# A change to a kernel

A Trainium2 kernel in raw Bass. Each change is traced through the code before it is run; then its result is given, and at the end why.

## The inputs

From the reference program:

~~~python
kernel_name = 'mk_flamingo_gated_d1_seqx_r8_34ac9a'
~~~

The reference program's inputs, by name, type and shape:

~~~text
x: float32 [16, 128, 256]
ctx_2048: float32 [16, 128, 256]
g_xattn: float32 [1]
g_ffn: float32 [1]
L0_xattn_ssm_kernel: float32 [16, 256]
L0_xattn_D: float32 [16]
L0_ffn_w_norm: float32 [256]
L0_ffn_w_router: float32 [256, 32]
L0_ffn_w_gate: float32 [32, 256, 176]
L0_ffn_w_up: float32 [32, 256, 176]
L0_ffn_w_down: float32 [32, 176, 256]
L0_ffn_sw_gate: float32 [256, 704]
L0_ffn_sw_up: float32 [256, 704]
L0_ffn_sw_down: float32 [704, 256]
L0_ffn_w_shared_gate: float32 [256, 1]
~~~

## The kernel

This version passes the check below. Parts that the changes do not touch are left out, as marked.

~~~python
from contextlib import ExitStack
# ... lines 2 to 7 stand in the diff
ACT = mybir.ActivationFunctionType
AX = mybir.AxisListType
P = 128
B, S, L = 16, 128, 256
HD = 8
H = S // HD
G, GB = 4, 4
NP_ = H // 2
E, K, F = 32, 4, 176
# ... lines 17 to 28 stand in the diff
LN_EPS, RMS_EPS = 1e-5, 1e-6
def flamingo_block(nc, x, ctx_in, g_xattn, g_ffn, ssm_kernel, ssm_D, w_norm, w_router, w_gate, w_up,
                   w_down, sw_gate, sw_up, sw_down, w_shared_gate, out):
    scratch_k = nc.dram_tensor("kernel_padded", [H, KPAD], F32).ap()
    buf = nc.dram_tensor("dispatched", [E * CAP, ROW], F32).ap()
    accs = [nc.dram_tensor(f"expert_sum{i}", [ACCR, L], F32).ap() for i in range(2)]
    with ExitStack() as stack:
        def sb(name, shape, dt=F32):
            return stack.enter_context(nc.sbuf_tensor(name, shape, dt))
        def ps(name, shape):
            return stack.enter_context(nc.psum_tensor(name, shape, F32))
# ... lines 40 to 70 stand in the diff
        tri = sb("tri", [P, P], BF16)
        ones = sb("ones", [P, P], BF16)
# ... lines 73 to 79 stand in the diff
        neg_half = sb("neg_half", [P, B])
        zrow = sb("zrow", [P, ROW])
        st6 = sb("st6", [P, B, 6])
        mvq = sb("mvq", [P, B, 2])
        vq = sb("vq", [P, B])
        rq = sb("rq", [P, B])
# ... lines 86 to 102 left out
        M = sb("M", [P, GB, E], BF16)
        carry = sb("carry", [P, E])
        rk = sb("rk", [P, GB, E])
        ge = sb("ge", [P, GB, E])
# ... lines 107 to 119 stand in the diff
        pd = ps("pd", [P, 2, L])
        pm = ps("pm", [P, 512])
# ... lines 122 to 132 stand in the diff
        ctx_sem = [sem(f"ctx_in{i}") for i in range(GB)]
        hankel_sem = [sem(f"hankel_in{i}") for i in range(HPARTS)]
        disp_sem = s["dispatched"]
        w_sem = [sem(f"w_in{i}") for i in range(U)]
# ... lines 137 to 144 left out
        def s_done(n):
            return n + 2
        def s_free(n):
            return n + 1
        def added(k):
            return 16 * k + 16
        block = stack.enter_context(nc.Block())
# ... lines 152 to 158 stand in the diff
                             x[GB * g:GB * g + GB].rearrange("b s l -> s b l")).then_inc(x_sem[g], 16)
            load_x(0)
# ... lines 161 to 167 stand in the diff
                h0, hn = i * H // HPARTS, H // HPARTS
                sp.dma_start(hankel[:, h0:h0 + hn, :],
                             bass.AP(scratch_k.tensor, scratch_k.offset + h0 * KPAD, [[1, P], [KPAD, hn], [1, L]])
                             ).then_inc(hankel_sem[i], 16)
            load_x(2)
# ... lines 173 to 189 stand in the diff
                sp.dma_start(a.rearrange("(n p) l -> p n l", p=P),
                             zrow[:, 0:L].rearrange("p (o r) -> p o r", o=1).broadcast_to([P, ACCR // P, L])).then_inc(s["acc_init"], 16)
            def weights(e, slot):
                sp.dma_start(wgu[:, slot, :, 0:F], w_gate[bass.ds(e, 1)].rearrange("o (p c) f -> p (o c) f", c=2)).then_inc(w_sem[slot], 16)
                sp.dma_start(wgu[:, slot, :, F:2 * F], w_up[bass.ds(e, 1)].rearrange("o (p c) f -> p (o c) f", c=2)).then_inc(w_sem[slot], 16)
                sp.dma_start(wd[0:FC, slot, :, :], w_down[bass.ds(e, 1)].rearrange("o (p c) f -> p (o c) f", c=2)).then_inc(w_sem[slot], 16)
            sp.wait_ge(s["conv_done"], NP_ * G)
            sp.wait_ge(s["o_ready"], NP_ * G)
            for e in range(U):
                weights(e, e)
            sp.wait_ge(disp_sem, 16 * GB * K * G)
            for e in range(U):
                sp.dma_start(xe[:, e, :], buf[e * CAP:(e + 1) * CAP, :]).then_inc(xe_sem[e], 16)
            with sp.Fori(1, E // U) as i:
                for u in range(U):
                    sp.wait_ge(s["e_y"], done(U * i + (u - U)))
                    weights(i * U + u, u)
                    sp.wait_ge(s["e_yout"], done(U * i + (u - U)))
                    sp.dma_start(xe[:, u, :], buf[bass.ds((i * U + u) * CAP, CAP), :]).then_inc(xe_sem[u], 16)
            sp.wait_ge(add_sem[0], added(E // 2 - 1))
            sp.wait_ge(add_sem[1], added(E // 2 - 1))
            for g in range(G):
                for i in range(2):
                    sp.dma_start(arena[:, (2 * g + i) * GB * L:(2 * g + i + 1) * GB * L].rearrange("p (b l) -> p b l", l=L),
                                 accs[i][g * GB * P:(g + 1) * GB * P, :].rearrange("(b p) l -> p b l", p=P)).then_inc(facc[g], 16)
            for g in range(G):
                sp.wait_ge(s["fin_add"], g + 1)
                sp.dma_start(out[GB * g:GB * g + GB].rearrange("b s l -> s b l"), x_sb[:, GB * g:GB * g + GB, :]).then_inc(s["out_done"], 16)
            sp.wait_ge(s["out_done"], 16 * G)
        @block.gpsimd
        def _(pool):
            step = [0]
            def link(ins):
# ... lines 223 to 237 stand in the diff
                pool.tensor_tensor(dst_, src_, neg_half[:, 0:n], ALU.pow).then_inc(sem_, 1)
            pool.memset(flip[:], 0.0).then_inc(s["pool_step"], 1)
            step[0] += 1
            pool.wait_ge(s["pool_step"], step[0])
# ... lines 242 to 248 left out
            link(pool.iota(ide[:, 0:1], pattern=[[0, 1]], base=B * S, channel_multiplier=1))
            link(pool.tensor_copy(zrow[:, ROW - 1:ROW], ide[:, 0:1]))
# ... lines 251 to 254 left out
            link(pool.iota(iota_e[:], pattern=[[1, E]], base=0, channel_multiplier=0, allow_small_or_imprecise_dtypes=True))
            link(pool.iota(slot0[:], pattern=[[CAP, E]], base=0, channel_multiplier=0, allow_small_or_imprecise_dtypes=True))
            link(pool.iota(tok[:], pattern=[[S, B]], base=0, channel_multiplier=1, allow_small_or_imprecise_dtypes=True))
            link(pool.memset(carry[:], 0.0))
# ... lines 259 to 265 stand in the diff
                    ins = pool.tensor_tensor(o[:, :, blk], i0, i1, ALU.mult)
                ins.then_inc(s["kv_ready"], 1)
            query_scales(1)
            pool.wait_ge(s["k_evac"], GB)
            for p in range(NP_):
# ... lines 271 to 273 left out
            def send(g):
                pool.wait_ge(s["dst_ready"], g + 1)
                pool.wait_ge(s["rows_ready"], g + 1)
                pool.sem_inc(s["send_open"], 1)
                for b in range(GB):
                    for k in range(K):
                        pool.indirect_dma_start(buf, bass.IndirectOffsetOnAxis(ap=dsu[:, b * K + k:b * K + k + 1], axis=0),
                                                rows[:, b, :], None, bounds_check=last_slot, oob_is_err=False
# ... lines 282 to 286 left out
                rsqrt(r2[:], v2[:], s["powed"], GB)
            def next_products(g):
                for p in range(NP_):
                    pool.wait_ge(s["conv_done"], NP_ * g + p + 1)
# ... lines 291 to 297 stand in the diff
                send(g - 1)
                next_products(g)
                scales(g)
            send(G - 2)
            scales(G - 1)
            send(G - 1)
            pool.wait_ge(s["acc_init"], 32)
            def add(i, u, first):
                pool.wait_ge(s["e_yout"], done(U * i + u))
                if not first:
                    pool.wait_ge(add_sem[u % 2], added(U // 2 * i + (u // 2 - 1)))
                pool.sem_inc(s["send_open"], 1)
                pool.indirect_dma_start(accs[u % 2], bass.IndirectOffsetOnAxis(ap=ide[:, u:u + 1], axis=0),
                                        ye[:, u, :], None, compute_op=ALU.add, bounds_check=last_row
                                        ).then_inc(add_sem[u % 2], 16)
            for u in range(U):
                add(0, u, u < 2)
            with pool.Fori(1, E // U) as i:
                for u in range(U):
                    add(i, u, False)
        @block.scalar
        def _(act_e):
            def evac_inputs(t):
                g, b = t // GB, t % GB
                act_e.wait_ge(s["tr1_done"], t + 1)
                act_e.activation(kT[:, g].rearrange("m p (c b h) i -> m c p b (h i)", c=2, b=GB)[:, :, :, b],
                                 tbank[b][:, 0:2 * P].rearrange("m (c p r) -> m c p r", c=2, p=NP_), ACT.Copy
                                 ).then_inc(s["k_evac"], 1)
                act_e.activation(qT[:, g].rearrange("m p (h c b) i -> m c (p h) b i", c=2, b=GB)[:, :, :, b],
                                 tbank[b][:, 2 * P:4 * P].rearrange("m (c h i) -> m c h i", c=2, i=HD), ACT.Copy
                                 ).then_inc(s["q_evac"], 1)
            for t in range(GB):
                evac_inputs(t)
            for n in range(8):
                act_e.wait_ge(s["flip_done"], n + 1)
# ... lines 333 to 349 stand in the diff
                act_e.wait_ge(s["base_coef"], g + 1)
                for b in range(GB):
                    xb = x_sb[:, bass.ds(g * GB + b, 1), :].rearrange("p o l -> p (o l)")
                    ins = act_e.activation(xb, xb, ACT.Identity, bias=bb[:, b:b + 1], scale=ba[:, b:b + 1])
                ins.then_inc(s["base_ready"], 1)
            def exps(g):
                act_e.wait_ge(s["topk_ready"], g + 1)
                for b in range(GB):
# ... lines 358 to 365 stand in the diff
            act_e.wait_ge(s["wn_in"], 16)
            xn_parts(0)
# ... lines 368 to 380 stand in the diff
                for c in range(2):
                    ins = act_e.activation(xeT[:, u % 2, c, :], Y[:, 2 + u % 2, c * P:(c + 1) * P], ACT.Copy,
                                           scale=wn[:, c:c + 1])
                ins.then_inc(s["e_xT"], 1)
            def e_step(i, u, last=False):
                if not last:
                    e_xT(U * i + (u + 1), u + 1)
                act_e.wait_ge(s["e_gu"], done(U * i + u))
                act_e.wait_ge(s["e_act"], free(U * i + u))
                act_e.activation(sge[:, u % 2, :], Y[:, u % 2, 0:F], ACT.Silu).then_inc(s["e_silu"], 1)
            act_e.sem_inc(s["e_xT"], CREDIT)
            e_xT(0, 0)
            with act_e.Fori(0, E // U - 1) as i:
# ... lines 394 to 398 left out
        def _(dve):
            def chain(base):
                n = [0]
                def link(ins):
                    n[0] += 1
                    ins.then_inc(s["dve_step"], 1)
                    dve.wait_ge(s["dve_step"], base + n[0])
                link.n = n
                return link
            def x_tile(g, b):
                return x_sb[:, bass.ds(g * GB + b, 1), :].rearrange("p o l -> p (o l)")
            for n in ("act_ready", "down_used"):
# ... lines 411 to 417 stand in the diff
                    ins = dve.bn_stats(st6[:, b, :], x_sb[:, b, :])
                link0(ins)
                for b in range(GB * g, GB * g + GB):
                    ins = dve.bn_aggr(mvq[:, b, :], st6[:, b, :])
                link0(ins)
                dve.tensor_scalar(vq[:, GB * g:GB * g + GB], mvq[:, GB * g:GB * g + GB, 1], LN_EPS, None, ALU.add
                                  ).then_inc(s["stats_ready"], 1)
            def query(t):
# ... lines 426 to 428 left out
                dve.tensor_scalar(q_st[:, t % GB, :], x_sb[:, t, :], mvq[:, t, 0:1], rq[:, t:t + 1],
                                  ALU.subtract, ALU.mult).then_inc(s["q_ready"], 1)
# ... lines 431 to 436 left out
            for g in range(2, G):
                q_stats(g)
            n0 = link0.n[0]
            def mult(g, p):
                if p >= 2 or not (isinstance(g, int) and g == 0):
                    dve.wait_ge(s["o_ready"], NP_ * g + (p - 1))
                dve.wait_ge(s["conv_done"], NP_ * g + p + 1)
                y = Y[:, 2 * (p % 2):2 * (p % 2) + 2, :].rearrange("l a (e n) -> l (a e) n", n=64)[:, :, 0:48]
                y = y.rearrange("l e (a r t) -> l e a r t", a=3, r=4)
                q = qT[:, bass.ds(g, 1), p].rearrange("l o e i -> l (o e) i")
                qs = [q[:, :, 4 * i:4 * i + 4] for i in range(2)]
                z = Z[:, p % 2]
                dve.tensor_tensor(z[:, :, 0:4, 0:4], y[:, :, 0],
                                  qs[0].rearrange("l e (r t) -> l e r t", r=1).broadcast_to([P, 16, 4, 4]), ALU.mult)
                dve.tensor_tensor(z[:, :, 4:8, 0:4].rearrange("l e t r -> l e r t"), y[:, :, 1],
                                  qs[0].rearrange("l e (r t) -> l e r t", t=1).broadcast_to([P, 16, 4, 4]), ALU.mult)
                dve.tensor_tensor(z[:, :, :, 4:8], y[:, :, 1:3].rearrange("l e a r t -> l e (a r) t"),
                                  qs[1].rearrange("l e (r t) -> l e r t", r=1).broadcast_to([P, 16, 8, 4]), ALU.mult
                                  ).then_inc(s["y_used"], 1)
            def reduce(g, p):
                dve.wait_ge(s["y_used"], NP_ * g + p + 1)
# ... lines 458 to 467 stand in the diff
                for b in range(2 * half, 2 * half + 2):
                    ins = dve.scalar_tensor_tensor(out=x_tile(gs, b), in0=pd[:, b % 2, :], scalar=sgf[:, b:b + 1],
                                                   in1=x_tile(gs, b), op0=ALU.mult, op1=ALU.add)
                ins.then_inc(s["down_used"], 1)
            NL = 26
            def tokens(g, shared):
                link = chain(n0 + NL * g)
                dve.wait_ge(s["oT_done"], g + 1)
                for b in range(GB):
                    ins = dve.scalar_tensor_tensor(out=x_tile(g, b), in0=Y0[:, b, :], scalar=tg[:, 0:1],
                                                   in1=x_tile(g, b), op0=ALU.mult, op1=ALU.add)
# ... lines 479 to 483 left out
                dve.sem_inc(s["wait_held"], 1)
                for b in range(GB):
                    ins = dve.bn_aggr(mv[:, b, :], st6[:, b, :])
# ... lines 487 to 493 stand in the diff
                dve.tensor_scalar(v2[:], v2[:], RMS_EPS, None, ALU.add).then_inc(s["var_ready"], 1)
                link(dve.tensor_scalar(ba[:], rstd[:], tg[:, 1:2], None, ALU.mult))
                link(dve.tensor_tensor(bb[:], ba[:], mv[:, :, 0], ALU.mult))
# ... lines 497 to 503 stand in the diff
                for b in range(GB):
                    ins = dve.tensor_scalar(rows[:, b, 0:L], x_tile(g, b), mv[:, b, 0:1], rr[:, b:b + 1],
                                            ALU.subtract, ALU.mult)
# ... lines 507 to 512 stand in the diff
                dve.wait_ge(s["lg_done"], g + 1)
                link(dve.tensor_copy(lg[:], pm[:].rearrange("p (b n) -> p b n", b=GB)[:, :, 0:NR]))
                dve.sem_inc(s["wait_held"], 1)
# ... lines 516 to 518 left out
                dve.tensor_scalar(nmx[:], mx[:, :, 0], -1.0, None, ALU.mult).then_inc(s["topk_ready"], 1)
# ... lines 520 to 526 left out
                with nc.allow_low_precision(reason="sums of zeros and at most one 1"):
                    dve.tensor_reduce(M[:], oh[:].rearrange("p b k e -> p b e k"), AX.X, ALU.add).then_inc(s["m_ready"], 1)
                dve.wait_ge(s["exp_done"], g + 1)
                link(dve.reciprocal(esum[:], esum[:]))
                link(dve.tensor_scalar(esum[:], esum[:], tg[:, 1:2], None, ALU.mult))
                for b in range(GB):
                    dve.tensor_scalar(rows[:, b, L:L + E], ex[:, b, :], esum[:, b:b + 1], None, ALU.mult)
                    ins = dve.tensor_copy(rows[:, b, L + E:ROW], tok[:, bass.ds(g * GB + b, 1)])
                ins.then_inc(s["rows_ready"], 1)
                link(dve.tensor_scalar(ez[:], ez[:], 1.0, None, ALU.add))
                link(dve.reciprocal(ez[:], ez[:]))
                link(dve.tensor_scalar(sgf[:], ez[:], tg[:, 1:2], None, ALU.mult))
                assert link.n[0] == NL - NS, link.n[0]
            NS = 6
            def slots(g):
                link = chain(n0 + NL * g + NL - NS)
                dve.wait_ge(s["rank_done"], g + 1)
                link(dve.tensor_tensor(rk[:], pm[:, 0:GB * E].rearrange("p (b e) -> p b e", b=GB),
                                       carry[:].rearrange("p (b e) -> p b e", b=1).broadcast_to([P, GB, E]), ALU.add))
                dve.tensor_tensor(carry[:], carry[:], pm[:, GB * E:(GB + 1) * E], ALU.add)
                link(dve.tensor_scalar(ge[:], rk[:], float(CAP), FAR, ALU.is_ge, ALU.mult))
                link(dve.tensor_tensor(rk[:], rk[:], slot0[:].rearrange("p (b e) -> p b e", b=1).broadcast_to([P, GB, E]), ALU.add))
                link(dve.tensor_tensor(rk[:], rk[:], ge[:], ALU.add))
                link(dve.tensor_tensor(pk[:], oh[:], rk[:].rearrange("p b (k e) -> p b k e", k=1).broadcast_to([P, GB, K, E]), ALU.mult))
                link(dve.tensor_reduce(dst[:], pk[:], AX.X, ALU.add))
                dve.tensor_copy(dsu[:], dst[:].rearrange("p b k -> p (b k)")).then_inc(s["dst_ready"], 1)
# ... lines 553 to 555 left out
            for p in range(NP_):
                mult(0, p)
                if p:
                    reduce(0, p - 1)
                for t in TILES_AT[p]:
                    if t + GB < B:
                        query(t + GB)
            reduce(0, NP_ - 1)
            dve.wait_ge(s["q_evac"], B)
            dve.wait_ge(s["tanh_done"], 1)
            tokens(0, False)
            with dve.Fori(1, G) as g:
                for p in range(NP_):
                    mult(g, p)
                    if p == 0:
# ... lines 571 to 585 stand in the diff
                dve.sem_inc(s[n], CREDIT)
            def e_act(e, u):
                dve.wait_ge(s["e_silu"], e + 1)
                dve.wait_ge(s["e_atr"], free(e))
                dve.tensor_tensor(ae[:, u % 2, :], sge[:, u % 2, :], Y[:, u % 2, F:2 * F], ALU.mult).then_inc(s["e_act"], 1)
            def e_aT(e, u):
                dve.wait_ge(s["e_atr"], done(e))
                dve.wait_ge(s["e_y"], free(e))
                dve.tensor_copy(aeT[:, u % 2], (pg, pu)[u % 2][0:FC, 0:2 * CAP].rearrange("f (c n) -> f c n", c=2)
                                ).then_inc(s["e_aT"], 1)
            def e_yout(i, u, first):
                e = U * i + u
                if not first:
                    dve.wait_ge(add_sem[u % 2], added(U // 2 * i + (u // 2 - U // 2)))
                dve.wait_ge(s["e_y"], done(e))
                dve.tensor_copy(ide[:, u:u + 1], xe[:, u, ROW - 1:ROW])
                dve.tensor_scalar(ye[:, u, :], (pd[:, 0, :], pm[:, 0:L])[u % 2], xe[:, u, bass.ds(e + L, 1)], None,
                                  ALU.mult).then_inc(s["e_yout"], 1)
            def e_step(i, u, first=False, last=False):
# ... lines 605 to 609 left out
                e_yout(i, u, first)
# ... lines 611 to 613 left out
            for u in range(U):
                e_step(0, u, first=True)
# ... lines 616 to 620 left out
            for g in range(G):
                dve.wait_ge(facc[g], 32)
                xs = x_sb[:, GB * g:GB * g + GB, :].rearrange("p b l -> p (b l)")
                for i in range(2):
                    a = arena[:, (2 * g + i) * GB * L:(2 * g + i + 1) * GB * L]
                    if i:
                        dve.wait_ge(s["fin_load"], g + 1)
                    dve.tensor_tensor(xs, xs, a, ALU.add).then_inc(s["fin_add" if i else "fin_load"], 1)
        @block.tensor
        def _(pe):
            pe.wait_ge(s["ident_ready"], 1)
            def input_transposes(t):
# ... lines 633 to 637 left out
                for c in range(2):
                    pe.transpose(tbank[b][:, c * P:(c + 1) * P], ctx_st[:, b, c * P:(c + 1) * P], ident[:])
                for c in range(2):
                    ins = pe.transpose(tbank[b][:, (2 + c) * P:(3 + c) * P], q_st[:, b, c * P:(c + 1) * P], ident[:])
# ... lines 642 to 644 left out
            for n in range(8):
# ... lines 646 to 649 left out
                pe.matmul(Y[:, n % 4, :], flip[:], hankel[:, 2 * n:2 * n + 2, :].rearrange("m h l -> m (h l)"),
                          start=True, stop=True).then_inc(s["flip_done"], 1)
            def conv(g, p, first):
                pe.wait_ge(s["kv_ready"], NP_ * g + p + 1)
                if p >= 2:
                    pe.wait_ge(s["y_used"], NP_ * g + p - 1)
                elif not first:
                    pe.wait_ge(s["x1_ready"], g) if p == 0 else pe.wait_ge(s["xnT_ready"], 2 * g)
# ... lines 658 to 687 stand in the diff
                for b in range(GB):
                    for c in range(2):
                        ins = pe.transpose(Y0[:, b, c * P:(c + 1) * P], oT[:, c * GB + b, :], ident[:])
                ins.then_inc(s["oT_done"], 1)
            def xn_transposes(g):
                pe.wait_ge(s["xn_ready"], g + 1)
                for b in range(GB):
                    for c in range(2):
                        ins = pe.transpose(Y1[:, b, c, :], rows[:, b, c:L:2], ident[:])
# ... lines 697 to 705 stand in the diff
                for b in range(GB):
                    ins = pe.transpose(pm[:, b * P:(b + 1) * P], lgT[:, b * S:(b + 1) * S], ident[:])
                ins.then_inc(s["lg_done"], 1)
            def rank(g):
                pe.wait_ge(s["m_ready"], g + 1)
                for b in range(GB):
                    o = pm[:, b * E:(b + 1) * E]
# ... lines 713 to 715 left out
                for a in range(GB):
                    ins = pe.matmul(pm[:, GB * E:(GB + 1) * E], ones[:], M[:, a, :], start=(a == 0), stop=(a == GB - 1))
                ins.then_inc(s["rank_done"], 1)
            pe.wait_ge(s["tt_ready"], 8)
            for p in range(NP_):
# ... lines 721 to 744 stand in the diff
                down(g - 1, 1)
                logit_transposes(g)
            gate_up(G - 1, 0)
            rank(G - 1)
            for j in range(1, NJ):
                gate_up(G - 1, j)
            down(G - 1, 0)
            down(G - 1, 1)
            for n in ("e_gu", "e_atr", "e_y"):
                pe.sem_inc(s[n], CREDIT)
            pe.wait_ge(s["down_used"], s_done(2 * G - 1))
            pe.wait_ge(s["dst_ready"], G)
            def x_tr(e, i, u):
                pe.wait_ge(xe_sem[u], 16 * i + 16)
                pe.wait_ge(s["e_xT"], free(e))
                for c in range(2):
                    ins = pe.transpose(Y[:, 2 + u % 2, c * P:(c + 1) * P], xe[:, u, c:L:2], ident[:])
                ins.then_inc(s["e_tr"], 1)
            def gate_up_e(e, i, u):
# ... lines 764 to 766 left out
                for c in range(2):
                    ins = pe.matmul(Y[:, u % 2, 0:2 * F], xeT[:, u % 2, c, :], wgu[:, u, c, :], start=(c == 0), stop=(c == 1))
                ins.then_inc(s["e_gu"], 1)
            def a_tr(e, u):
                pe.wait_ge(s["e_act"], done(e))
                pe.wait_ge(s["e_aT"], free(e))
                for c in range(2):
                    ins = pe.transpose((pg, pu)[u % 2][0:FC, c * CAP:(c + 1) * CAP], ae[:, u % 2, c:F:2], ident[:])
                ins.then_inc(s["e_atr"], 1)
            def down_e(e, u):
                pe.wait_ge(s["e_aT"], done(e))
                pe.wait_ge(s["e_yout"], free(e))
                for c in range(2):
                    ins = pe.matmul((pd[:, 0, :], pm[:, 0:L])[u % 2], aeT[:, u % 2, c, :], wd[0:FC, u, c, :],
                                    start=(c == 0), stop=(c == 1))
                ins.then_inc(s["e_y"], 1)
            def at(i, u):
                return U * i + u, i + u // U, u % U
            def e_step(i, u, last):
                for ahead, part in ((3, x_tr), (2, gate_up_e)):
                    if not last or u + ahead < U:
                        part(*at(i, u + ahead))
                if not last or u + 1 < U:
                    a_tr(at(i, u + 1)[0], (u + 1) % U)
                down_e(at(i, u)[0], u)
            x_tr(*at(0, 0))
            x_tr(*at(0, 1))
            gate_up_e(*at(0, 0))
            x_tr(*at(0, 2))
            gate_up_e(*at(0, 1))
# ... lines 797 to 805 left out
def kernel(**inputs):
# ... lines 807 to 812 left out
    for name in _INS:
        a = _np.ascontiguousarray(inputs[name])
        arrays[f"in_{name}_dram"] = a
        args.append(nc.dram_tensor(f"in_{name}_dram", a.shape, _mybir.dt.from_np(a.dtype), kind="ExternalInput").ap())
    args.append(nc.dram_tensor("out_0_dram", (B, S, L), F32, kind="ExternalOutput").ap())
# ... lines 818 to 820 left out
~~~

## The check

Each version is built for the chip and then run in the instruction-level simulator with its race detector on. The run must end, and the outputs must be finite and agree with the reference within bounds. A version can fail by a data race, a semaphore race, a deadlock, NaN or inf, wrong values, a read of memory that it has not written, or a refusal by the build. The simulator fills memory that was never written with NaN and refuses most reads of bytes that still belong to an earlier tile.

## Change 1, to the kernel above

~~~diff
--- before.py
+++ after.py
@@ -2,6 +2,7 @@
 import concourse.bass as bass
 from concourse import mybir
 F32 = mybir.dt.float32
+F32R = mybir.dt.float32r
 BF16 = mybir.dt.bfloat16
 U32 = mybir.dt.uint32
 ALU = mybir.AluOpType
@@ -17,12 +18,15 @@
 FC = F // 2
 CAP = 128
 FS = 704
-NJ = (FS + P - 1) // P
+NF = FS // P
+FR = FS - NF * P
+NJ = NF + 1
 ROW = L + E + 1
 NR = E + 1
 U = 8
 ACCR = B * S + CAP
 KPAD = 384
+KVR = 8
 HPARTS = 4
 TILES_AT = [[4, 5], [6], [7, 8], [9], [10, 11], [12], [13, 14], [15]]
 FAR = 1.0e6
@@ -40,31 +44,53 @@
         def sem(name):
             return stack.enter_context(nc.semaphore(name))
         x_sb = sb("x_sb", [P, B, L])
-        KT, QT, TTN, KVN = 4096, 4096, H * L, NP_ * 2 * GB * 2 * 48
+        KT, QT, TTN, KVN = 4096, 4096, H * L, KVR * 2 * GB * 2 * 48
         WGU, WD = 2 * 2 * F, 2 * L
-        arena = sb("arena", [P, max(KT + QT + TTN + KVN, U * (WGU + WD))])
+        e_sizes = [U * WGU, U * WD, U * ROW, 2 * 2 * CAP, 2 * F, 2 * F, 2 * 2 * CAP, U * L]
+        arena = sb("arena", [P, max(KT + QT + TTN + KVN, sum(e_sizes))])
         kT = arena[:, 0:KT].rearrange("m (g p e i) -> m g p e i", g=G, p=NP_, i=HD)
         qT = arena[:, KT:KT + QT].rearrange("l (g p e i) -> l g p e i", g=G, p=NP_, i=HD)
         TT = arena[:, KT + QT:KT + QT + TTN].rearrange("m (h l) -> m h l", h=H)
         o_kv = KT + QT + TTN
-        kv = arena[:, o_kv:o_kv + KVN].rearrange("m (p e n) -> m p e n", p=NP_, n=48)
-        wgu = arena[:, 0:U * WGU].rearrange("p (e c f) -> p e c f", e=U, c=2)
-        wd = arena[:, U * WGU:U * (WGU + WD)].rearrange("p (e c f) -> p e c f", e=U, c=2)
+        kv = arena[:, o_kv:o_kv + KVN].rearrange("m (p e n) -> m p e n", p=KVR, n=48)
+        e_parts, at = [], 0
+        for n in e_sizes:
+            e_parts.append(arena[:, at:at + n])
+            at += n
+        wgu = e_parts[0].rearrange("p (e c f) -> p e c f", e=U, c=2)
+        wd = e_parts[1].rearrange("p (e c f) -> p e c f", e=U, c=2)
+        xe = e_parts[2].rearrange("p (e r) -> p e r", e=U)
+        xeT = e_parts[3].rearrange("p (e c n) -> p e c n", e=2, c=2)
+        sge = e_parts[4].rearrange("p (e f) -> p e f", e=2)
+        ae = e_parts[5].rearrange("p (e f) -> p e f", e=2)
+        aeT = e_parts[6][0:FC].rearrange("p (e c n) -> p e c n", e=2, c=2)
+        ye = e_parts[7].rearrange("p (e l) -> p e l", e=U)
         ctx_st = sb("ctx_st", [P, GB, L])
         q_st = sb("q_st", [P, GB, L])
         Z = sb("Z", [P, 2, 16, HD, HD])
         oT = sb("oT", [P, 2 * GB, S])
-        xnT = sb("xnT", [P, 2, B * S])
-        hankel = xnT[:].rearrange("m c (h l) -> m (c h) l", l=L)
+        LO, HI = 0, 1
+        def split(name, shape, more=0):
+            with nc.sbuf_tensor(name + "_raw", [P, shape[0] * shape[1] + more], F32) as raw:
+                pass
+            low = sb(name + "_low", [P] + shape, F32R)
+            high = sb(name + "_high", [P] + shape, F32R)
+            return raw, (low, high)
+        xnT = [sb("xnT_" + n, [P, 2, GB * S], F32R) for n in ("low", "high")]
+        raw, act = split("act", [NJ, GB * S], H * L - NJ * GB * S)
+        act_raw = raw[:, 0:NJ * GB * S].rearrange("p (j n) -> p j n", j=NJ)
+        hankel = raw[:, 0:H * L].rearrange("m (h l) -> m h l", l=L)
         rows = sb("rows", [P, GB, ROW])
-        act = sb("act", [P, NJ, GB * S])
-        silu_s = sb("silu_s", [P, GB * S])
-        swgu = sb("swgu", [P, 2, FS + NJ * P])
-        swd = sb("swd", [P, NJ, L])
-        wr = sb("wr", [P, 2, P])
+        silu_s = ctx_st[:, 0:2].rearrange("p a l -> p (a l)")
+        lgT = ctx_st[:, 2:4].rearrange("p a l -> p (a l)")
+        raw, swgu = split("swgu", [2, 2 * FS])
+        swgu_raw = raw[:].rearrange("p (c f) -> p c f", c=2)
+        raw, swd = split("swd", [NJ, L])
+        swd_raw = raw[:].rearrange("p (j l) -> p j l", j=NJ)
+        raw, wr = split("wr", [2, P])
+        wr_raw = raw[:].rearrange("p (c e) -> p c e", c=2)
         wsg = sb("wsg", [P, 2])
         wn = sb("wn", [P, 2])
-        lgT = sb("lgT", [P, GB * S])
         lg = sb("lg", [P, GB, NR])
         ident = sb("ident", [P, P])
         flip = sb("flip", [P, P])
@@ -73,7 +99,7 @@
         iota_e = sb("iota_e", [P, E])
         slot0 = sb("slot0", [P, E])
         tok = sb("tok", [P, B])
-        kp = sb("kp", [H, KPAD])
+        kp = Z[0:H].rearrange("p a e j i -> p (a e j i)")[:, 0:KPAD]
         d_sb = sb("d_sb", [H, 1])
         gates = sb("gates", [P, 2])
         tg = sb("tg", [P, 2])
@@ -107,13 +133,9 @@
         pk = sb("pk", [P, GB, K, E])
         dst = sb("dst", [P, GB, K])
         dsu = sb("dsu", [P, GB * K], U32)
-        xe = sb("xe", [P, U, ROW])
-        xeT = sb("xeT", [P, 2, 2, CAP])
-        sge = sb("sge", [P, 2, F])
-        ae = sb("ae", [P, 2, F])
-        aeT = sb("aeT", [FC, 2, 2, CAP])
-        ye = sb("ye", [P, U, L])
         ide = sb("ide", [P, U], U32)
+        def f32(ap):
+            return ap.bitcast(F32)
         Y = ps("Y", [P, 4, 512])
         pg = ps("pg", [P, 512])
         pu = ps("pu", [P, 512])
@@ -122,11 +144,11 @@
         tbank = [pg[:], pu[:], pd[:].rearrange("p a l -> p (a l)"), pm[:]]
         Y0 = Y[:, 0:2, :].rearrange("p a (b l) -> p (a b) l", l=L)
         Y1 = Y[:, 2:4, :].rearrange("p a (b c n) -> p (a b) c n", b=2, c=2)
-        names = """send_open wait_held ker_in gate_in wr_in wr_ready wn_in sw_in kpad_out buf_init acc_init
+        names = """send_open wait_held ker_in gate_in wr_in wr_ready wn_in sw_in swd_in w_high w_low kpad_out buf_init acc_init
             out_done consts ident_ready kp_zero kp_ready z_ready tanh_done stats_ready rq_ready powed q_ready tr1_done
             k_evac q_evac flip_done tt_ready kv_ready conv_done y_used o_ready oT_done x1_ready var_ready base_coef
-            base_ready xn_ready xn_tr xnT_ready lgT_done lgT_ready lg_done topk_ready exp_done rows_ready m_ready
-            rank_done dst_ready dispatched gate_done up_done silu_done act_ready down_done down_used dve_step pool_step
+            base_ready xn_ready xn_tr xnT_high xnT_ready lgT_done lgT_ready lg_done topk_ready exp_done rows_ready m_ready
+            rank_done dst_ready dispatched gate_done up_done silu_done act_ready act_high act_low down_done down_used dve_step pool_step
             e_tr e_xT e_gu e_silu e_act e_atr e_aT e_y e_yout fin_add fin_load""".split()
         s = {n: sem(n) for n in names}
         x_sem = [sem(f"x_in{g}") for g in range(G)]
@@ -152,7 +174,7 @@
         @block.sync
         def _(sp):
             sp.wait_ge(s["kp_zero"], 1)
-            sp.dma_start(kp[:, 127:127 + L], ssm_kernel).then_inc(s["ker_in"], 16)
+            sp.dma_start(kp[:, P - 1:P - 1 + L], ssm_kernel).then_inc(s["ker_in"], 16)
             sp.dma_start(d_sb[:], ssm_D.rearrange("(h o) -> h o", o=1)).then_inc(s["ker_in"], 16)
             def load_x(g):
                 sp.dma_start(x_sb[:, GB * g:GB * g + GB, :],
@@ -161,7 +183,7 @@
             for b in range(GB):
                 sp.dma_start(ctx_st[:, b, :], ctx_in[b]).then_inc(ctx_sem[b], 16)
             sp.wait_ge(s["kp_ready"], 1)
-            sp.dma_start(scratch_k, kp[:]).then_inc(s["kpad_out"], 16)
+            sp.dma_start(scratch_k, kp).then_inc(s["kpad_out"], 16)
             load_x(1)
             sp.wait_ge(s["kpad_out"], 16)
             for i in range(HPARTS):
@@ -173,17 +195,20 @@
             load_x(3)
             sp.dma_start(gates[:, 0:1], g_xattn.partition_broadcast(P)).then_inc(s["gate_in"], 16)
             sp.dma_start(gates[:, 1:2], g_ffn.partition_broadcast(P)).then_inc(s["gate_in"], 16)
-            sp.dma_start(wr[:, :, 0:E], w_router.rearrange("(p c) e -> p c e", c=2)).then_inc(s["wr_in"], 16)
+            sp.dma_start(wr_raw[:, :, 0:E], w_router.rearrange("(p c) e -> p c e", c=2)).then_inc(s["wr_in"], 16)
             sp.dma_start(wsg[:], w_shared_gate.rearrange("(p c) e -> p (c e)", c=2)).then_inc(s["wr_in"], 16)
             sp.dma_start(wn[:], w_norm.rearrange("(p c) -> p c", c=2)).then_inc(s["wn_in"], 16)
             for t in range(GB, B):
                 sp.wait_ge(s["tr1_done"], t - GB + 1)
                 sp.dma_start(ctx_st[:, t % GB, :], ctx_in[t]).then_inc(ctx_sem[t % GB], 16)
-            for j, w in enumerate((sw_gate, sw_up)):
-                sp.dma_start(swgu[:, :, j * FS:(j + 1) * FS], w.rearrange("(p c) f -> p c f", c=2)).then_inc(s["sw_in"], 16)
-            full = FS // P
-            sp.dma_start(swd[:, 0:full, :], sw_down[0:full * P, :].rearrange("(j p) l -> p j l", p=P)).then_inc(s["sw_in"], 16)
-            sp.dma_start(swd[0:FS - full * P, full, :], sw_down[full * P:FS, :]).then_inc(s["sw_in"], 16)
+                if t == 2 * GB - 1:
+                    for j, w in enumerate((sw_gate, sw_up)):
+                        w = w.rearrange("(p c) f -> p c f", c=2)
+                        rest = 2 * NF * P + j * FR
+                        sp.dma_start(swgu_raw[:, :, j * NF * P:(j + 1) * NF * P], w[:, :, 0:NF * P]).then_inc(s["sw_in"], 16)
+                        sp.dma_start(swgu_raw[:, :, rest:rest + FR], w[:, :, NF * P:]).then_inc(s["sw_in"], 16)
+                    sp.dma_start(swd_raw[:, 0:NF, :], sw_down[0:NF * P, :].rearrange("(j p) l -> p j l", p=P)).then_inc(s["swd_in"], 16)
+                    sp.dma_start(swd_raw[0:FR, NF, :], sw_down[NF * P:FS, :]).then_inc(s["swd_in"], 16)
             sp.wait_ge(s["z_ready"], 1)
             sp.dma_start(buf.rearrange("(e p) r -> p e r", p=P), zrow[:].rearrange("p (o r) -> p o r", o=1).broadcast_to([P, E, ROW])).then_inc(s["buf_init"], 16)
             for a in accs:
@@ -223,15 +248,14 @@
                 step[0] += 1
                 ins.then_inc(s["pool_step"], 1)
                 pool.wait_ge(s["pool_step"], step[0])
-            link(pool.memset(kp[:], 0.0))
+            link(pool.memset(kp, 0.0))
             pool.sem_inc(s["kp_zero"], 1)
             link(pool.memset(ident[:], 0.0))
             link(pool.affine_select(out=ident[:], in_=ident[:], compare_op=ALU.not_equal, fill=1.0, base=0,
                                     pattern=[[-1, P]], channel_multiplier=1))
             pool.sem_inc(s["ident_ready"], 1)
             link(pool.memset(neg_half[:], -0.5))
-            link(pool.memset(wr[:, :, NR:], 0.0))
-            link(pool.memset(swgu[:, :, 2 * FS:], 0.0))
+            link(pool.memset(wr_raw[:, :, NR:], 0.0))
             last_slot = pool.to_reg(E * CAP - 1)
             last_row = pool.to_reg(ACCR - 1)
             def rsqrt(dst_, src_, sem_, n):
@@ -259,7 +283,7 @@
             pool.sem_inc(s["consts"], 1)
             def products(g, p):
                 k = kT[:, bass.ds(g, 1), p].rearrange("m o e i -> m (o e) i")
-                o = kv[:, p].rearrange("m e (a r t) -> m e a r t", a=3, r=4)
+                o = kv[:, p % KVR].rearrange("m e (a r t) -> m e a r t", a=3, r=4)
                 for blk, (lo, hi) in enumerate(((0, 0), (0, 4), (4, 4))):
                     i0 = k[:, :, lo:lo + 4].rearrange("m e (r t) -> m e r t", t=1).broadcast_to([P, 16, 4, 4])
                     i1 = k[:, :, hi:hi + 4].rearrange("m e (t r) -> m e t r", t=1).broadcast_to([P, 16, 4, 4])
@@ -291,7 +315,15 @@
                     products(g + 1, p)
             pool.wait_ge(s["k_evac"], 2 * GB)
             next_products(0)
+            def low(ready, low_, raw, high):
+                pool.wait_ge(s["w_high"], ready)
+                pool.tensor_tensor(low_, raw, f32(high), ALU.subtract).then_inc(s["w_low"], 1)
+            low(1, wr[LO][:], wr_raw, wr[HI][:])
             scales(0)
+            for c in range(2):
+                low(c + 2, swgu[LO][:, c], swgu_raw[:, c], swgu[HI][:, c])
+            low(4, swd[LO][:, 0:NF], swd_raw[:, 0:NF], swd[HI][:, 0:NF])
+            low(5, swd[LO][0:FR, NF], swd_raw[0:FR, NF], swd[HI][0:FR, NF])
             pool.wait_ge(s["k_evac"], B)
             pool.wait_ge(s["buf_init"], 16)
             with pool.Fori(1, G - 1) as g:
@@ -333,17 +365,28 @@
                 act_e.activation(TT[:, 2 * n:2 * n + 2, :], Y[:, n % 4, :].rearrange("m (h l) -> m h l", h=2), ACT.Copy
                                  ).then_inc(s["tt_ready"], 1)
             act_e.wait_ge(s["wr_in"], 32)
-            act_e.activation(wr[:, :, E], wsg[:], ACT.Copy).then_inc(s["wr_ready"], 1)
+            act_e.activation(wr_raw[:, :, E], wsg[:], ACT.Copy).then_inc(s["wr_ready"], 1)
             def silu_chunk(gs, j):
                 act_e.wait_ge(s["gate_done"], NJ * gs + j + 1)
                 act_e.wait_ge(s["act_ready"], s_free(NJ * gs + j))
+                if j < NF:
+                    ins = act_e.activation(silu_s[:], pg[:], ACT.Silu)
+                else:
+                    ins = act_e.activation(silu_s[P - FR:P, :], pg[0:FR, :], ACT.Silu)
+                ins.then_inc(s["silu_done"], 1)
+            def act_high(gs, j):
                 w = min(P, FS - j * P)
-                act_e.activation(silu_s[0:w, :], pg[0:w, :], ACT.Silu).then_inc(s["silu_done"], 1)
+                act_e.wait_ge(s["act_ready"], s_done(NJ * gs + j))
+                act_e.activation(act[HI][0:w, j, :], act_raw[0:w, j, :], ACT.Copy).then_inc(s["act_high"], 1)
+            def shared_parts(gs):
+                for j in range(NJ):
+                    silu_chunk(gs, j)
+                    act_high(gs, j)
             def xn_parts(g):
                 act_e.wait_ge(s["xn_tr"], g + 1)
                 for c in range(2):
-                    o = xnT[:, c, bass.ds(g * GB * S, GB * S)].rearrange("p (b n) -> p b n", b=GB)
-                    act_e.activation(o, Y1[:, :, c, :], ACT.Copy, scale=wn[:, c:c + 1]).then_inc(s["xnT_ready"], 1)
+                    act_e.activation(xnT[HI][:, c].rearrange("p (b n) -> p b n", b=GB), Y1[:, :, c, :], ACT.Copy,
+                                     scale=wn[:, c:c + 1]).then_inc(s["xnT_high"], 1)
                 act_e.wait_ge(s["lgT_done"], g + 1)
                 act_e.activation(lgT[:], pm[:], ACT.Copy).then_inc(s["lgT_ready"], 1)
             def base_rows(g):
@@ -358,8 +401,16 @@
                     act_e.activation(ex[:, b, :], lg[:, b, 0:E], ACT.Exp, bias=nmx[:, b:b + 1],
                                      accum_out=esum[:, b:b + 1])
                 act_e.activation(ez[:], lg[:, :, E], ACT.Exp, scale=-1.0).then_inc(s["exp_done"], 1)
+            act_e.wait_ge(s["wr_ready"], 1)
+            act_e.activation(wr[HI][:], wr_raw, ACT.Copy).then_inc(s["w_high"], 1)
             for t in range(GB, B):
                 evac_inputs(t)
+            act_e.wait_ge(s["sw_in"], 64)
+            for c in range(2):
+                act_e.activation(swgu[HI][:, c], swgu_raw[:, c], ACT.Copy).then_inc(s["w_high"], 1)
+            act_e.wait_ge(s["swd_in"], 32)
+            act_e.activation(swd[HI][:, 0:NF], swd_raw[:, 0:NF], ACT.Copy).then_inc(s["w_high"], 1)
+            act_e.activation(swd[HI][0:FR, NF], swd_raw[0:FR, NF], ACT.Copy).then_inc(s["w_high"], 1)
             act_e.sem_inc(s["silu_done"], 1)
             act_e.wait_ge(s["gate_in"], 32)
             act_e.activation(tg[:], gates[:], ACT.Tanh).then_inc(s["tanh_done"], 1)
@@ -368,13 +419,11 @@
             base_rows(0)
             exps(0)
             with act_e.Fori(1, G) as g:
-                for j in range(NJ):
-                    silu_chunk(g - 1, j)
+                shared_parts(g - 1)
                 xn_parts(g)
                 base_rows(g)
                 exps(g)
-            for j in range(NJ):
-                silu_chunk(G - 1, j)
+            shared_parts(G - 1)
             def e_xT(e, u):
                 act_e.wait_ge(s["e_tr"], e + 1)
                 act_e.wait_ge(s["e_gu"], free(e))
@@ -411,7 +460,7 @@
                 dve.sem_inc(s[n], 1)
             link0 = chain(0)
             dve.wait_ge(s["ker_in"], 32)
-            dve.tensor_tensor(kp[:, 127:128], kp[:, 127:128], d_sb[:], ALU.add).then_inc(s["kp_ready"], 1)
+            dve.tensor_tensor(kp[:, P - 1:P], kp[:, P - 1:P], d_sb[:], ALU.add).then_inc(s["kp_ready"], 1)
             def q_stats(g):
                 dve.wait_ge(x_sem[g], 16)
                 for b in range(GB * g, GB * g + GB):
@@ -458,10 +507,18 @@
                 dve.tensor_reduce(oT[:, :, 2 * HD * p:2 * HD * (p + 1)].rearrange("l e (a j) -> l a e j", a=2),
                                   Z[:, p % 2].rearrange("l (a e) j t -> l a e j t", a=2), AX.X, ALU.add).then_inc(s["o_ready"], 1)
             def act_chunk(gs, j):
+                dve.wait_ge(s["silu_done"], s_done(NJ * gs + j))
+                if j < NF:
+                    dve.wait_ge(s["up_done"], NF * gs + j + 1)
+                    ins = dve.tensor_tensor(act_raw[:, j, :], silu_s[:], pu[:], ALU.mult)
+                else:
+                    ins = dve.tensor_tensor(act_raw[0:FR, j, :], silu_s[P - FR:P, :], pg[P - FR:P, :], ALU.mult)
+                ins.then_inc(s["act_ready"], 1)
+            def act_low(gs, j):
                 w = min(P, FS - j * P)
-                dve.wait_ge(s["silu_done"], s_done(NJ * gs + j))
-                dve.wait_ge(s["up_done"], NJ * gs + j + 1)
-                dve.tensor_tensor(act[0:w, j, :], silu_s[0:w, :], pu[0:w, :], ALU.mult).then_inc(s["act_ready"], 1)
+                dve.wait_ge(s["act_high"], NJ * gs + j + 1)
+                dve.tensor_tensor(act[LO][0:w, j, :], act_raw[0:w, j, :], f32(act[HI][0:w, j, :]), ALU.subtract
+                                  ).then_inc(s["act_low"], 1)
             def down_evac(gs, half):
                 dve.wait_ge(s["down_done"], 2 * gs + half + 1)
                 dve.wait_ge(s["base_ready"], gs + 1)
@@ -487,7 +544,7 @@
                 link(ins)
                 dve.tensor_scalar(v1[:], mv[:, :, 1], LN_EPS, None, ALU.add).then_inc(s["x1_ready"], 1)
                 if shared:
-                    act_chunk(g - 1, 4)
+                    act_chunk(g - 1, 3)
                 dve.wait_ge(s["powed"], 2 * g + 1)
                 link(dve.tensor_tensor(v2[:], rstd[:], rstd[:], ALU.mult))
                 link(dve.tensor_tensor(v2[:], v2[:], mv[:, :, 1], ALU.mult))
@@ -497,7 +554,8 @@
                 link(dve.tensor_scalar(bb[:], bb[:], -1.0, None, ALU.mult))
                 link(dve.tensor_scalar(ba[:], ba[:], 1.0, None, ALU.add))
                 if shared:
-                    act_chunk(g - 1, 5)
+                    act_low(g - 1, 3)
+                    act_chunk(g - 1, 4)
                 dve.wait_ge(s["powed"], 2 * g + 2)
                 link(dve.tensor_tensor(rr[:], rstd[:], r2[:], ALU.mult))
                 dve.wait_ge(disp_sem, 16 * GB * K * g)
@@ -507,6 +565,15 @@
                 ins.then_inc(s["xn_ready"], 1)
                 dve.wait_ge(s["xn_ready"], g + 1)
                 dve.sem_inc(s["base_coef"], 1)
+                if shared:
+                    act_low(g - 1, 4)
+                    act_chunk(g - 1, 5)
+                    act_low(g - 1, 5)
+                for c in range(2):
+                    dve.wait_ge(s["xnT_high"], 2 * g + c + 1)
+                    dve.scalar_tensor_tensor(out=xnT[LO][:, c].rearrange("p (b n) -> p b n", b=GB), in0=Y1[:, :, c, :],
+                                             scalar=wn[:, c:c + 1], in1=f32(xnT[HI][:, c]).rearrange("p (b n) -> p b n", b=GB),
+                                             op0=ALU.mult, op1=ALU.subtract).then_inc(s["xnT_ready"], 1)
                 if shared:
                     down_evac(g - 1, 0)
                     down_evac(g - 1, 1)
@@ -571,15 +638,19 @@
                         slots(g - 1)
                     else:
                         reduce(g, p - 1)
-                    if p % 2 and p < NP_ - 1:
-                        act_chunk(g - 1, p // 2)
+                    if p < NP_ - 1:
+                        if p % 2:
+                            act_chunk(g - 1, p // 2)
+                        elif p:
+                            act_low(g - 1, p // 2 - 1)
                 reduce(g, NP_ - 1)
-                act_chunk(g - 1, 3)
                 tokens(g, True)
             act_chunk(G - 1, 0)
             slots(G - 1)
             for j in range(1, NJ):
+                act_low(G - 1, j - 1)
                 act_chunk(G - 1, j)
+            act_low(G - 1, NJ - 1)
             down_evac(G - 1, 0)
             down_evac(G - 1, 1)
             for n in ("e_act", "e_aT", "e_yout"):
@@ -658,30 +729,39 @@
                 for hh in range(2):
                     h = 2 * p + hh
                     yv = Y[:, 2 * (p % 2) + hh, :].rearrange("l (c b n) -> l c b n", c=2, b=GB)[:, :, :, 0:48]
-                    kvv = kv[:, p].rearrange("m (c b h) n -> m c b h n", c=2, b=GB)[:, :, :, hh]
+                    kvv = kv[:, p % KVR].rearrange("m (c b h) n -> m c b h n", c=2, b=GB)[:, :, :, hh]
                     pe.matmul(yv[:, 0], TT[:, h, 0:P], kvv[:, 0], start=True, stop=True)
                     pe.matmul(yv[:, 1], TT[:, h, P:L], kvv[:, 0], start=True, stop=False)
                     ins = pe.matmul(yv[:, 1], TT[:, h, 0:P], kvv[:, 1], start=False, stop=True)
                 ins.then_inc(s["conv_done"], 1)
+            PARTS = ((HI, HI), (HI, LO), (LO, HI))
+            def split_product(out_, operands):
+                n = len(PARTS) * len(operands)
+                for k in range(n):
+                    lhsT, rhs = operands[k // len(PARTS)]
+                    a, b = PARTS[k % len(PARTS)]
+                    ins = pe.matmul(out_, lhsT(a), rhs(b), start=(k == 0), stop=(k == n - 1))
+                return ins
+            def columns(w, c, o):
+                return (lambda part: w[part][:, c, o:o + P]), (lambda part: xnT[part][:, c, :])
             def gate_up(gs, j):
-                rhs = [xnT[:, c, bass.ds(gs * GB * S, GB * S)] for c in range(2)]
                 pe.wait_ge(s["silu_done"], s_free(NJ * gs + j))
                 pe.wait_ge(s["xnT_ready"], 2 * gs + 2)
-                for c in range(2):
-                    ins = pe.matmul(pg[:], swgu[:, c, j * P:(j + 1) * P], rhs[c], start=(c == 0), stop=(c == 1))
-                ins.then_inc(s["gate_done"], 1)
-                pe.wait_ge(s["act_ready"], s_free(NJ * gs + j))
-                for c in range(2):
-                    ins = pe.matmul(pu[:], swgu[:, c, FS + j * P:FS + (j + 1) * P], rhs[c], start=(c == 0), stop=(c == 1))
-                ins.then_inc(s["up_done"], 1)
+                if j == 0:
+                    pe.wait_ge(s["act_ready"], s_free(NJ * gs))
+                first = j * P if j < NF else 2 * NF * P
+                split_product(pg[:], [columns(swgu, c, first) for c in range(2)]).then_inc(s["gate_done"], 1)
+                if j < NF:
+                    pe.wait_ge(s["act_ready"], s_free(NJ * gs + j))
+                    split_product(pu[:], [columns(swgu, c, (NF + j) * P) for c in range(2)]).then_inc(s["up_done"], 1)
             def down(gs, half):
-                pe.wait_ge(s["act_ready"], s_done(NJ * gs + (NJ - 1)))
+                pe.wait_ge(s["act_low"], NJ * gs + NJ)
                 pe.wait_ge(s["down_used"], s_free(2 * gs + half))
                 for b in range(2 * half, 2 * half + 2):
-                    for j in range(NJ):
+                    def chunk(j):
                         w = min(P, FS - j * P)
-                        ins = pe.matmul(pd[:, b % 2, :], act[0:w, j, b * S:(b + 1) * S], swd[0:w, j, :],
-                                        start=(j == 0), stop=(j == NJ - 1))
+                        return (lambda part: act[part][0:w, j, b * S:(b + 1) * S]), (lambda part: swd[part][0:w, j, :])
+                    ins = split_product(pd[:, b % 2, :], [chunk(j) for j in range(NJ)])
                 ins.then_inc(s["down_done"], 1)
             def out_tr(g):
                 pe.wait_ge(s["o_ready"], NP_ * g + NP_)
@@ -697,9 +777,7 @@
                 ins.then_inc(s["xn_tr"], 1)
             def logits(g):
                 pe.wait_ge(s["xnT_ready"], 2 * g + 2)
-                for c in range(2):
-                    ins = pe.matmul(pm[:], wr[:, c, :], xnT[:, c, bass.ds(g * GB * S, GB * S)],
-                                    start=(c == 0), stop=(c == 1))
+                ins = split_product(pm[:], [columns(wr, c, 0) for c in range(2)])
                 ins.then_inc(s["lgT_done"], 1)
             def logit_transposes(g):
                 pe.wait_ge(s["lgT_ready"], g + 1)
@@ -721,24 +799,23 @@
                 conv(0, p, True)
                 for t in TILES_AT[p]:
                     input_transposes(t)
-            pe.wait_ge(s["wr_in"], 32)
-            pe.wait_ge(s["wr_ready"], 1)
-            pe.wait_ge(s["sw_in"], 64)
             pe.wait_ge(s["consts"], 1)
             out_tr(0)
             xn_transposes(0)
+            pe.wait_ge(s["w_low"], 1)
             logits(0)
             logit_transposes(0)
+            pe.wait_ge(s["w_low"], 4)
             with pe.Fori(1, G) as g:
                 for p in range(NP_):
                     conv(g, p, False)
                     if p == 0:
                         rank(g - 1)
-                    if p % 2:
+                    if p % 2 and p < NP_ - 1:
                         gate_up(g - 1, p // 2)
                 out_tr(g)
-                gate_up(g - 1, 4)
-                gate_up(g - 1, 5)
+                for j in range(3, NJ):
+                    gate_up(g - 1, j)
                 xn_transposes(g)
                 down(g - 1, 0)
                 logits(g)
~~~

### Trace

1. The diff in order.
- Header: F32R, NF=5, FR=704-640=64, NJ=6, KVR=8.
- Arena: expert tiles xe, xeT, sge, ae, aeT, ye move into it; kv is indexed `p % KVR`.
- xnT shrinks to one group, as low and high parts.
- `split` makes raw, low and high for act, swgu, swd, wr. hankel sits in the act raw; silu_s and lgT sit in ctx_st; kp sits in Z.
- Semaphores: swd_in, w_high, w_low, xnT_high, act_high, act_low.
- SP: weight loads at t==7, in raw layout.
- Pool: `low(...)` for wr, swgu, swd; one memset goes.
- ACT: high copies, new last silu chunk, xnT[HI].
- DVE: act_chunk, act_low, xnT[LO], new interleaving.
- PE: three-part products; last gate and up chunk share pg; waits change.

2. Space. Removed or replaced floats per partition: xnT 4096, act 3072, silu 512, swgu 2944, swd 1536, wr 256, lgT 512, kp 384, expert tiles 6088 (2312+512+352+352+512+2048), in all 19400. New: 2048+6144+5632+3072+512=17408. Arena: KT+QT+TTN+KVN=12288+6144=18432; e_sizes sum to 5632+4096+2312+512+352+352+512+2048=15816, so it does not grow. Space falls.

3. Do the arena aliases collide? wgu/wd cover 0..9728 and xe 9728..12040, over kT, qT and TT. SP first waits `conv_done` NP_*G and `o_ready` NP_*G. The remaining tiles, 12040..15816, lie over the end of TT and over kv, and are written only after an xe load has led to e_tr. The final loads use 0..8192, behind both add_sem waits, hence after the expert matmuls. kv with p%8 and NP_=8 is unchanged.

4. Does `split` line up? The raw is opened and closed, then low is opened at the same place on a stack allocation. act raw is 3072+1024=4096 floats; act_raw is exactly act[LO], and hankel's last 1024 floats spill into act[HI]. Hankel is read by the flip matmuls, which precede conv and every act write. For swgu (2816), swd (1536) and wr (256) raw equals low. Each subtraction reads and writes the same element at the same address, so no half of a two-port mode meets the other's data.

5. kp in Z: 384 of 2048 floats on 16 partitions. Its last read is the store `scratch_k, kp`, then kpad_out, hankel, flip, tt_ready, conv_done, and only then mult writes Z. silu_s and lgT: PE reads ctx_st for tile 15 before out_tr(0), and both writers wait on later PE work. Closed.

6. Weight layout. Gate columns 0..639, up 640..1279, gate rest 1280..1343, up rest 1344..1407. Chunk 5 starts at 2*NF*P=1280 and takes 128 columns: pg partitions 0..63 are gate and 64..127 up. ACT reads pg[0:64] into silu_s[64:128]; DVE multiplies it by pg[64:128] into act_raw[0:64]. All columns are loaded, so the removed memset is not missed. The wr padding is still memset on raw, before the later Pool work that feeds the query transposes ACT has waited for.

7. Weight semaphores. ACT increments w_high for wr (1), swgu (2,3), swd (4,5), after sw_in 64 (four DMAs) and swd_in 32 (two). Pool increments w_low five times, yet PE waits only for 4. Is swd[LO][0:64,5] ready for down(0,0)? That down waits act_low 6. DVE reaches act_low(0,5) in tokens(1), after `powed` 3, which comes from scales(1) on Pool, behind low(5). The Trainium skill's page "GPSIMD Engine Reference" says each core works through instructions in order and that completion needs all eight cores, so the later increment covers low(5). Closed by `dve.wait_ge(s["powed"], 2 * g + 1)`.

8. PSUM pg/pu reuse. silu_done and act_ready start at 1. Chunk n of gate waits silu_done n+1: all earlier silus. Chunk 0 of group 1 waits act_ready 7, which is the credit plus six, so DVE has left pg after chunk 5. up_done counts five a group and DVE waits 5*gs+j+1. In chunk 5 DVE waits silu_done n+2 before reading pg, so ACT and DVE do not read that bank together.

9. act parts. ACT high(j) waits act_ready n+2; DVE low(j) waits act_high n+1; down waits act_low 6*gs+6. Group 1 chunk 0 overwrites act only after up_done of a gate_up issued behind both downs of group 0, and the TensorE page states matmuls complete in order. Closed.

10. Waiting cycle? Trip g=1: DVE does chunks 0,1,2 at p=1,3,5 and lows 0,1,2 at p=2,4,6; PE gives gates 0,1,2 at p=1,3,5. After out_tr, PE gives 3,4,5: gate 4 needs silu 3, and its up needs chunk 3; DVE does chunk 3, low 3, chunk 4, then xn, low 4, chunk 5, low 5. ACT alternates silu and high in the same order. Then PE transposes, down(0,0) has its act_low, ACT writes xnT[HI], DVE writes LO, logits follow, then down 1. Trip g=3 repeats it; the tail runs low(j-1), chunk(j), low(5), down. Pool's low(1) needs only ACT's early wr copy. No cycle.

11. xnT holds one group. ACT writes group g after xn_tr g+1, issued behind all gate_up(g-1) and logits(g-1). Y1 is free for conv(g,1) at xnT_ready 2g, now from DVE after its second read, which also followed both ACT reads.

12. Do ACT and DVE touch one PSUM bank together? After xnT_high 2g+1, DVE reads Y1[:, :, 0, :] while ACT can read Y1[:, :, 1, :]; both span banks 2 and 3. The Trainium skill's PSUM page says reads by two engines of one bank and quadrant collide on silicon. Both are reads of disjoint columns, so as an access race there is no conflicting write. The semaphores do not separate them; whether the check counts read against read as a bank conflict is not settled by the printed lines. This stays open.

13. Operands and values. Both matmul operands are F32R and are written by ACT, DVE or Pool into F32R tensors; DMA only writes the F32 raws, so no cast. Scalar_tensor_tensor has one PSUM input. HI·HI+HI·LO+LO·HI drops only LO·LO. Each product has 6 or 18 matmuls, start on the first and stop on the last. The NL count is unchanged because no new linked instruction was added. Closed.

14. Waits, layouts and aliases close. The riskiest access is the Y1 read in step 12; its data are ordered by `dve.wait_ge(s["xnT_high"], 2 * g + c + 1)`, and the remaining overlap is read with read. The forecast is a pass, with a bank conflict there as the main alternative.

Verdict before the run: it passes the check (chance of passing: 66 in 100).

### Result

The version failed with a data race.

~~~text
PsumBankConflict: PSUM bank conflict (core 0): DVE READ(Y) and the earlier Activation READ(Y) both use PSUM bank 2, partitions 0-31, and nothing orders them: the earlier instruction is Activation instruction #49 and engine DVE is only synchronized with Activation instructions through #48.
Prior Instruction I-866 : ACT Activation out=[dt.float32r@xnT_high_set+512:[[1024, 128], [1, 512]]] in=[dt.float32@Y_set+1152:[[2048, 128], [256, 4], [1, 128]], 0, dt.float32@wn_set+1:[[2, 128], [1, 1]], 0] func=ActivationFunctionType.Copy  update:S[xnT_high]++1
Current Instruction I-1357 : DVE TensorScalarPtr wait:S[xnT_high]>=1 out=[dt.float32r@xnT_low_set:[[1024, 128], [1, 512]]] in=[dt.float32@Y_set+1024:[[2048, 128], [256, 4], [1, 128]], dt.float32@wn_set:[[2, 128], [1, 1]], dt.float32@xnT_high_set:[[1024, 128], [1, 512]]] op0=AluOpType.mult reverse0=False op1=AluOpType.subtract reverse1=False apply_transpose=False is_tensor_scalar_addr=False is_scalar_tensor_tensor=True is_tensor_tensor_scan=False negate_second_output=False  update:S[xnT_ready]++1
~~~

## Trying a fix

Step 12 found it. Activation #49, `I-866`, reads `Y_set+1152`, the c=1 half; DVE `I-1357` reads `Y_set+1024` after `xnT_high` 1, so it is ordered only through #48. A repair must put both Activation reads before the first DVE read.

~~~diff
--- before.py
+++ after.py
@@ -571,5 +571,5 @@
                     act_low(g - 1, 5)
                 for c in range(2):
-                    dve.wait_ge(s["xnT_high"], 2 * g + c + 1)
+                    dve.wait_ge(s["xnT_high"], 2 * g + 2)
                     dve.scalar_tensor_tensor(out=xnT[LO][:, c].rearrange("p (b n) -> p b n", b=GB), in0=Y1[:, :, c, :],
                                              scalar=wn[:, c:c + 1], in1=f32(xnT[HI][:, c]).rearrange("p (b n) -> p b n", b=GB),
~~~

Both DVE reads of Y1 now follow both ACT reads. The next ACT work waits for `lgT_done`, behind the two `xnT_ready` increments, so no later ACT access meets them. Neither ACT copy needs DVE's low part, so no waiting cycle appears, and no count or size changes. The remaining risk is a fault in later work that the first stop hid, such as shared pg or the low weights, though their printed waits appear sufficient. Chance of passing: 82 in 100.

The patched version passed the check.

The run confirms that waiting for both ACT copies clears the conflict and that no second fault shows; the patched version was not run on a chip. The patch cures the fault. It gives up DVE's c=0 subtraction beside ACT's c=1 copy, which this layout could not allow. The cause's "must put both Activation reads before the first DVE read" is too strong: a `Y1` layout with one bank per c would also do.

## Why change 1 failed

The rule is on the Trainium skill's PSUM page: two engines may not use one bank and quadrant at the same time, reads against reads and disjoint columns included. Before the change, in the printed code, ACT alone read the transposes that `xn_transposes` writes to `Y1`, so no second reader of them needed ordering.

A chip would be harmed when the reads overlap: that page measured ScalarE read against VectorE read as `PSUM_COLLISION` with mostly wrong data.

The trace in hindsight. Step 12 found the exact pair and both banks, and noted the page's rule. It then set the rule aside with "there is no conflicting write" and left open whether the check counts "read against read as a bank conflict". The PSUM page includes reads against reads and says that disjoint columns do not help. Together with `dve.wait_ge(s["xnT_high"], 2 * g + c + 1)`, which for c=0 does not cover ACT's second copy, that showed a real hazard before the run. The check's text names "a data race" and does not mention bank conflicts; the result shows that it counts this one.

Step 14 repeated the error: it wrote that the waits "close" and passed over the remaining overlap as "read with read". The wait does order the data that DVE takes from `xnT[HI]`, but for c=0 it leaves ACT's second read of the same banks unordered. The sums in step 2 recount correctly (19400, 17408, 18432, 15816). The trace named no second fault, and the patched version showed none.

To carry over. When a second engine starts reading a PSUM tile that another engine reads in slices, map every slice to its banks and quadrants, and check that each read is ordered before or after every read by the other engine in the same bank and quadrant. Unordered reads there can collide, even at disjoint columns.
